# A change to a kernel

A Trainium2 kernel in Tile. Each change is traced through the code before it is run; then its result is given, and at the end why.

## The inputs

From the reference program:

~~~python
kernel_name = 'mk_sandwich_d1_jaxref_r8_e9f66d'
~~~

The reference program's inputs, by name, type and shape:

~~~text
L0_attn_x: float32 [1, 2048, 256]
L0_attn_wq_codes: float32 [256, 2048]
L0_attn_wq_scales: float32 [8, 2048]
L0_attn_bq: float32 [2048]
L0_attn_wk_codes: float32 [256, 2048]
L0_attn_wk_scales: float32 [8, 2048]
L0_attn_bk: float32 [2048]
L0_attn_wv_codes: float32 [256, 2048]
L0_attn_wv_scales: float32 [8, 2048]
L0_attn_bv: float32 [2048]
L0_attn_wo_codes: float32 [2048, 256]
L0_attn_wo_scales: float32 [64, 256]
L0_attn_bo: float32 [256]
L0_ffn_Wr: float32 [256, 8]
L0_ffn_Wg: float32 [8, 256, 176]
L0_ffn_Wu: float32 [8, 256, 176]
L0_ffn_Wd: float32 [8, 176, 256]
~~~

## The kernel

This version passes the check below.

~~~python
from contextlib import ExitStack
import concourse.bass as bass
import concourse.tile as tile
from concourse import bass_isa, mybir
from concourse.masks import make_identity
from concourse._compat import with_exitstack
F32 = mybir.dt.float32
F32R = mybir.dt.float32r
BF = mybir.dt.bfloat16
HP = mybir.dt.float16
I32 = mybir.dt.int32
U32 = mybir.dt.uint32
AF = mybir.ActivationFunctionType
ALU = mybir.AluOpType
AX = mybir.AxisListType
PSUM = bass.MemoryType.PSUM
DRAM = bass.MemoryType.DRAM
S = 2048
D = 256
NH = 16
F = NH * 128
NT = S // 128
E = 8
I = 176
EI = E * I
NCH = EI // 128
EPS = 1e-5
ISQ = 1.0 / 128.0 ** 0.5
XS = 1024.0
PS = 16384.0
POOL_COLS = 512
@with_exitstack
def sandwich(
    ctx: ExitStack,
    tc: tile.TileContext,
    x: bass.AP,
    wq_codes: bass.AP,
    wq_scales: bass.AP,
    bq: bass.AP,
    wk_codes: bass.AP,
    wk_scales: bass.AP,
    bk: bass.AP,
    wv_codes: bass.AP,
    wv_scales: bass.AP,
    bv: bass.AP,
    wo_codes: bass.AP,
    wo_scales: bass.AP,
    bo: bass.AP,
    wr: bass.AP,
    wg: bass.AP,
    wu: bass.AP,
    wd: bass.AP,
    sel: bass.AP,
    sel8: bass.AP,
    out: bass.AP,
):
    nc = tc.nc
    const = ctx.enter_context(tc.tile_pool(name="const", bufs=1))
    dram = ctx.enter_context(tc.tile_pool(name="dram", bufs=1, space=DRAM))
    ot_d = [dram.tile([128, NH, 2, 512], HP, name=f"ot_d{b}") for b in range(4)]
    nhalf = const.tile([128, 4], F32)
    nc.gpsimd.memset(nhalf, -0.5)
    bqT = const.tile([128, NH], F32)
    bkT = const.tile([128, NH], F32)
    sig = const.tile([128, 4], F32)
    def rstd_of(mv, n, pool):
        v = pool.tile([128, n], F32, name="ln_v")
        nc.vector.tensor_scalar(v, mv[:, :, 1], EPS, None, ALU.add)
        r = pool.tile([128, n], F32, name="ln_r")
        nc.gpsimd.tensor_tensor(r, v, nhalf[:, :n], ALU.pow)
        return r
    manual = ctx.enter_context(tc.manual_schedule())
    ident = const.tile([128, 128], F32)
    ident_h = const.tile([128, 128], HP)
    iota8 = const.tile([128, 8], F32)
    one3 = const.tile([3, 128], F32)
    bvT = const.tile([128, NH], F32)
    bv3 = const.tile([128, NH, 3], BF)
    crow = const.tile([128, D], F32)
    rst = const.tile([128, 2, E], F32)
    rw = const.tile([128, 2, 2, E], F32R)
    res = const.tile([128, 2, NH], F32)
    def tail_consts(i):
        if i == 0:
            nc.sync.dma_start(out=bvT, in_=bv.rearrange("(h p) -> p h", p=128))
            nc.sync.dma_start(out=crow, in_=bo.partition_broadcast(128))
            nc.sync.dma_start(out=rst, in_=wr.rearrange("(kc p) e -> p kc e", p=128))
            make_identity(nc, ident)
            nc.gpsimd.iota(iota8, [[1, 8]], base=0, channel_multiplier=0,
                           allow_small_or_imprecise_dtypes=True)
            nc.gpsimd.memset(one3, 1.0)
        else:
            nc.gpsimd.tensor_copy(ident_h, ident)
            nc.gpsimd.tensor_copy(bv3[:, :, 0], bvT)
            nc.gpsimd.tensor_tensor(res[:, 0], bvT, bv3[:, :, 0], ALU.subtract)
            nc.gpsimd.tensor_copy(bv3[:, :, 1], res[:, 0])
            nc.gpsimd.tensor_tensor(res[:, 1], res[:, 0], bv3[:, :, 1], ALU.subtract)
            nc.gpsimd.tensor_copy(bv3[:, :, 2], res[:, 1])
            nc.gpsimd.tensor_copy(rw[:, 0], rst)
            nc.gpsimd.tensor_tensor(rw[:, 1], rst, rw[:, 0].bitcast(F32), ALU.subtract)
    small = ctx.enter_context(tc.tile_pool(name="small", bufs=4))
    proj_ctx = ExitStack()
    xpool = proj_ctx.enter_context(tc.tile_pool(name="xT", bufs=1, side="right"))
    xnT = xpool.tile([128, NT, 4, 128], HP)
    wpool = proj_ctx.enter_context(tc.tile_pool(name="w", bufs=2, side="right"))
    stage = proj_ctx.enter_context(tc.tile_pool(name="stage", bufs=1, side="right"))
    W = {}
    raw = {}
    def load_w(p, which, pool, eng, sbufs=1):
        codes, scales = {
            "q": (wq_codes, wq_scales),
            "k": (wk_codes, wk_scales),
            "v": (wv_codes, wv_scales),
        }[which]
        cols = bass.ts(p, 256)
        sc = pool.tile([128, 2, 256], F32, name="st_s", bufs=sbufs)
        sv = scales.rearrange("(kc b) n -> b kc n", b=4)
        for b in range(4):
            eng.dma_start(
                out=sc[32 * b : 32 * b + 32],
                in_=sv[b : b + 1, :, cols].to_broadcast([32, 2, 256]),
            )
        cd = pool.tile([128, 2, 256], F32, name="st_c", bufs=sbufs)
        eng.dma_start(
            out=cd, in_=codes.rearrange("(kc p) n -> p kc n", p=128)[:, :, cols]
        )
        raw[(p, which)] = (sc, cd)
    def scale_s(which):
        f = sig[:, 1:2] if which == "v" else 1.0 / XS
        ps, sc, cd = raw[(0, which)]
        nc.scalar.activation(sc, ps, AF.Copy, scale=f)
        raw[(0, which)] = (sc, cd)
    def dequant(p, which):
        sc, cd = raw.pop((p, which))
        f = sig[:, 1:2] if which == "v" else 1.0 / XS
        if p > 0:
            nc.gpsimd.tensor_scalar(sc, sc, f, 1.0, ALU.mult, ALU.mult)
        w = wpool.tile([128, 2, 256], BF, name="w" + which)
        nc.gpsimd.tensor_tensor(w, cd, sc, ALU.mult)
        W[(p, which)] = w
    psS = ctx.enter_context(tc.tile_pool(name="psS", bufs=3, space=PSUM))
    psA = ctx.enter_context(tc.tile_pool(name="psA", bufs=1, space=PSUM))
    kqv = ctx.enter_context(tc.tile_pool(name="kqv", bufs=2))
    soft_ctx, pt_ctx = ExitStack(), ExitStack()
    K = {}
    Q = {}
    V = {}
    pending = []
    def flush():
        while pending:
            pending.pop(0)()
    def proj_psum(tag):
        if tag == "s":
            return psS.tile([128, 2, 512], F32, name="pjs", tag="s", bufs=3)[:, 0]
        return psA.tile([128, 512], F32, name="pj", tag=tag)
    def proj_qk(which, h, b, tag="pj"):
        w = W[(h // 2, which)]
        bias = (bqT if which == "q" else bkT)[:, h : h + 1]
        ps = proj_psum(tag)
        col = bass.ts(h % 2, 128)
        n = 0
        for kc in range(2):
            for hl in range(2):
                nc.tensor.matmul(
                    ps, w[:, kc, col], xnT[:, 4 * b : 4 * b + 4, hl * 2 + kc, :],
                    start=(n == 0), stop=(n == 3),
                )
                n += 1
        t = kqv.tile([128, 2, 512], F32R, name=which + "T", bufs=8 if which == "k" else 2)
        nc.scalar.activation(t[:, 0, :], ps, AF.Identity, bias=bias)
        pending.append(lambda: nc.vector.scalar_tensor_tensor(
            t[:, 1, :], ps, bias, t[:, 0, :].bitcast(F32), ALU.add, ALU.subtract
        ))
        (Q if which == "q" else K)[(h, b)] = t
    def proj_v(p, t0, n, tag="pj"):
        w = W[(p, "v")]
        ps = proj_psum(tag)
        for j in range(n):
            i = 0
            for kc in range(2):
                for hl in range(2):
                    nc.tensor.matmul(
                        ps[:, bass.ts(j, 256)], xnT[:, t0 + j, hl * 2 + kc, :],
                        w[:, kc, :], start=(i == 0), stop=(i == 3),
                    )
                    i += 1
        if t0 % 4 == 0:
            V[(p, t0 // 4)] = kqv.tile([128, 2, 4, 256], HP, name="v", bufs=7)
        v = V[(p, t0 // 4)]
        sl = slice(t0 % 4, t0 % 4 + n)
        psv = ps[:, : n * 256].rearrange("p (t d) -> p t d", d=256)
        nc.scalar.copy(v[:, 0, sl, :], psv)
        pending.append(lambda: nc.vector.tensor_tensor(
            v[:, 1, sl, :], psv, v[:, 0, sl, :], ALU.subtract
        ))
    with tc.tile_pool(name="start", bufs=4) as st:
        xv = x.rearrange("b (c t p) d -> p (b c) t d", p=128, t=4)
        xts = [st.tile([128, 4, D], F32, name="xt") for c in range(4)]
        s8 = st.tile([8, 2, 128], F32, bufs=1)
        smax = st.tile([128, 128], F32, bufs=1)
        sc8 = st.tile([8, 3, 256], F32, bufs=1)
        nc.scalar.dma_start(out=s8, in_=sel8)
        for c in range(4):
            nc.sync.dma_start(out=xts[c], in_=xv[:, c])
        cds = {}
        for i, (which, codes, scales) in enumerate(
            (("k", wk_codes, wk_scales), ("q", wq_codes, wq_scales), ("v", wv_codes, wv_scales))
        ):
            nc.gpsimd.dma_start(out=sc8[:, i], in_=scales[:, 0:256])
            cd = st.tile([128, 2, 256], F32, name="cd0", bufs=3)
            nc.sync.dma_start(
                out=cd, in_=codes.rearrange("(kc p) n -> p kc n", p=128)[:, :, 0:256]
            )
            cds[which] = (i, cd)
        nc.scalar.dma_start(
            out=smax, in_=wv_scales.rearrange("b (c n) -> (b c) n", n=128)
        )
        nc.sync.dma_start(out=bkT, in_=bk.rearrange("(h p) -> p h", p=128))
        nc.sync.dma_start(out=bqT, in_=bq.rearrange("(h p) -> p h", p=128))
        for which, (i, cd) in cds.items():
            ps = psS.tile([128, 2, 512], F32, name="scb", tag="s", bufs=3)
            for kc in range(2):
                nc.tensor.matmul(
                    ps[:, 0, bass.ts(kc, 256)], s8[:, kc], sc8[:, i], start=True, stop=True
                )
            sc = st.tile([128, 2, 256], F32, name="sc0", bufs=3)
            raw[(0, which)] = (ps[:, 0].rearrange("p (k n) -> p k n", k=2), sc, cd)
        sm = st.tile([128, 4], F32, bufs=1)
        mvs, rs, nbs, xns, xhls = {}, {}, {}, {}, {}
        def ln0_stats(c):
            mvs[c] = st.tile([128, 4, 2], F32, name="mv")
            bs = st.tile([128, 4, 6], F32, name="bs")
            for t in range(4):
                nc.vector.bn_stats(bs[:, t], xts[c][:, t, :])
            for t in range(4):
                nc.vector.bn_aggr(mvs[c][:, t, :], bs[:, t])
            v = st.tile([128, 4], F32, name="v0")
            nc.vector.tensor_scalar(
                v, mvs[c][:, :, 1], EPS, 1.0 / (XS * XS), ALU.add, ALU.mult
            )
            rs[c] = st.tile([128, 4], F32, name="r0")
            nc.gpsimd.tensor_tensor(rs[c], v, nhalf, ALU.pow)
        def ln0_nb(c):
            nbs[c] = st.tile([128, 4], F32, name="nb0")
            nc.vector.scalar_tensor_tensor(
                nbs[c], mvs[c][:, :, 0], -1.0, rs[c], ALU.mult, ALU.mult
            )
        def ln0_norm(c, on_act):
            xns[c] = st.tile([128, 4, D], F32, name="xn", bufs=4)
            for t in range(4):
                r = rs[c][:, t : t + 1]
                if on_act:
                    nc.scalar.activation(
                        xns[c][:, t, :], xts[c][:, t, :], AF.Identity,
                        bias=nbs[c][:, t : t + 1], scale=r,
                    )
                else:
                    nc.vector.tensor_scalar(
                        xns[c][:, t, :], xts[c][:, t, :], mvs[c][:, t, 0:1], r,
                        ALU.subtract, ALU.mult,
                    )
        def ln0_high(c, direct=False):
            xhls[c] = st.tile([128, 4, 2, D], HP, name="xhl", bufs=4)
            if not direct:
                nc.scalar.copy(xhls[c][:, :, 0, :], xns[c])
                return
            for t in range(4):
                nc.scalar.activation(
                    xhls[c][:, t, 0, :], xts[c][:, t, :], AF.Identity,
                    bias=nbs[c][:, t : t + 1], scale=rs[c][:, t : t + 1],
                )
        def ln0_low(c, eng):
            eng.tensor_tensor(
                xhls[c][:, :, 1, :], xns[c], xhls[c][:, :, 0, :], ALU.subtract
            )
            nc.sync.dma_start_transpose(
                out=xnT[:, 4 * c : 4 * c + 4].rearrange("p t j q -> p (t j) q"),
                in_=xhls[c].rearrange("p t l d -> p (t l d)"),
            )
        ln0_stats(0)
        ln0_stats(1)
        scale_s("k")
        scale_s("q")
        ln0_nb(0)
        ln0_norm(0, False)
        ln0_high(0, True)
        nc.vector.tensor_reduce(sm[:, 0:1], smax, AX.X, ALU.max)
        ln0_nb(1)
        nc.vector.tensor_scalar(sm[:, 1:2], sm[:, 0:1], 1e-30, None, ALU.max)
        nc.gpsimd.partition_all_reduce(
            sm[:, 2:3], sm[:, 1:2], 128, bass_isa.ReduceOp.max
        )
        ln0_norm(1, True)
        ln0_high(1)
        ln0_stats(2)
        dequant(0, "k")
        nc.vector.tensor_scalar(
            sm.bitcast(I32)[:, 3:4], sm.bitcast(I32)[:, 2:3], 0x7F800000, None,
            ALU.bitwise_and,
        )
        ln0_low(0, nc.vector)
        nc.vector.tensor_scalar(sig[:, 2:3], sm[:, 3:4], 0.125, None, ALU.mult)
        ln0_stats(3)
        dequant(0, "q")
        ln0_nb(2)
        ln0_high(2, True)
        nc.vector.reciprocal(sig[:, 0:1], sig[:, 2:3])
        ln0_low(1, nc.vector)
        nc.vector.tensor_scalar(sig[:, 1:2], sig[:, 0:1], 1.0 / XS, None, ALU.mult)
        ln0_nb(3)
        ln0_high(3, True)
        scale_s("v")
        ln0_norm(2, False)
        ln0_low(2, nc.vector)
        ln0_norm(3, False)
        ln0_low(3, nc.vector)
        dequant(0, "v")
        proj_qk("k", 0, 0, "s")
        proj_qk("q", 0, 0)
        flush()
        proj_qk("k", 0, 1, "s")
        flush()
        proj_v(0, 0, 2, "pv")
        proj_v(0, 2, 2)
        flush()
    pt = pt_ctx.enter_context(tc.tile_pool(name="pt", bufs=2, reuse_waits="tile"))
    soft = soft_ctx.enter_context(tc.tile_pool(name="soft", bufs=2, reuse_waits="tile"))
    PT = {}
    def scores_half(h, t, half, m):
        q = Q[(h, t // 4)]
        qc = bass.ts(t % 4, 128)
        s = psS.tile([128, 2, 512], F32, name="s")
        for j in range(2):
            k = K[(h, 2 * half + j)]
            nc.tensor.matmul(s[:, j, :], q[:, 0, qc], k[:, 0, :], start=True, stop=False)
            nc.tensor.matmul(s[:, j, :], q[:, 0, qc], k[:, 1, :], start=False, stop=False)
        for j in range(2):
            k = K[(h, 2 * half + j)]
            nc.tensor.matmul(s[:, j, :], q[:, 1, qc], k[:, 0, :], start=False, stop=True)
        nc.vector.tensor_reduce(
            m[:, half : half + 1], s.rearrange("p a b -> p (a b)"), AX.X, ALU.max
        )
        return s
    def negmax(m):
        nc.vector.tensor_scalar(
            m[:, 2:3], m[:, 0:1], m[:, 1:2], -ISQ, ALU.max, ALU.mult
        )
    def softmax(h, t, ss, m):
        p = soft.tile([128, S], F32, name="p")
        for half in range(2):
            nc.scalar.activation(
                p[:, bass.ts(half, 1024)], ss[half].rearrange("p a b -> p (a b)"),
                AF.Exp, bias=m[:, 2:3], scale=ISQ, accum_out=m[:, 3 + half : 4 + half],
            )
        return p
    def recip(m):
        nc.vector.tensor_scalar(
            m[:, 5:6], m[:, 3:4], m[:, 4:5], 1.0 / PS, ALU.add, ALU.mult
        )
        nc.vector.reciprocal(m[:, 6:7], m[:, 5:6])
    def high_part(h, t, m, p):
        ph = soft.tile([128, S], HP, name="ph", bufs=3)
        nc.scalar.activation(ph, p, AF.Copy, scale=m[:, 6:7])
        if t % 4 == 0:
            PT[(h, t // 4)] = pt.tile([128, 4, 32, 128], HP, name="pt")
        nc.sync.dma_start_transpose(
            out=PT[(h, t // 4)][:, t % 4, 0:16, :], in_=ph
        )
        return ph
    CV = S - POOL_COLS
    def low_part(h, t, m, p, ph):
        pl = soft.tile([128, S], HP, name="pl")
        nc.vector.scalar_tensor_tensor(
            pl[:, :CV], p[:, :CV], m[:, 6:7], ph[:, :CV], ALU.mult, ALU.subtract
        )
        if CV < S:
            pr = soft.tile([128, POOL_COLS], F32, name="pr", bufs=1)
            nc.gpsimd.tensor_scalar(pr, p[:, CV:], m[:, 6:7], 1.0, ALU.mult, ALU.mult)
            nc.gpsimd.tensor_tensor(pl[:, CV:], pr, ph[:, CV:], ALU.subtract)
        nc.sync.dma_start_transpose(
            out=PT[(h, t // 4)][:, t % 4, 16:32, :], in_=pl
        )
    pvps = {}
    def pv_part(h, b, c0, c1):
        d = PT[(h, b)]
        if c0 == 0:
            pvps[(h, b)] = psA.tile([128, 512], F32, name="pv")
        ps = pvps[(h, b)]
        dc = bass.ts(h % 2, 128)
        for c in range(c0, c1):
            v = V[(h // 2, c // 4)]
            vh, vl = v[:, 0, c % 4, dc], v[:, 1, c % 4, dc]
            nc.tensor.matmul(ps, vh, d[:, :, c, :], start=(c == 0), stop=False)
            nc.tensor.matmul(ps, vh, d[:, :, 16 + c, :], start=False, stop=False)
            nc.tensor.matmul(ps, vl, d[:, :, c, :], start=False, stop=(c == 15))
        if c1 == 16:
            if (h, b) == (NH - 1, 3):
                o = kqv.tile([128, 2, 512], HP, name="o_last", tag="v", bufs=7)
            else:
                o = soft.tile([128, 2, 512], HP, name="o", bufs=1)
            nc.scalar.activation(o[:, 0, :], ps, AF.Copy, scale=1.0 / PS)
            nc.vector.scalar_tensor_tensor(
                o[:, 1, :], ps, 1.0 / PS, o[:, 0, :], ALU.mult, ALU.subtract
            )
            nc.gpsimd.dma_start(out=ot_d[b][:, h], in_=o)
    QK = {0: ("q", 0, 1), 2: ("k", 1, 0), 4: ("q", 0, 2), 6: ("k", 1, 1),
          8: ("q", 0, 3), 10: ("k", 1, 2), 12: ("q", 1, 0), 14: ("k", 1, 3)}
    def fill(h, t):
        p = h // 2
        if h == 0 and t < 6:
            proj_v(0, 4 + 2 * t, 2, "pv")
        if t in QK:
            kind, dh, b = QK[t]
            if h + dh < NH:
                proj_qk(kind, h + dh, b)
        elif h % 2 == 0:
            if t in (3, 5) and h > 0:
                proj_v(p, 12 + (t - 3) // 2, 1)
            elif t == 7 and h > 0:
                proj_v(p, 14, 2)
            elif t >= 9 and p + 1 < NH // 2:
                proj_v(p + 1, (t - 9) // 2, 1)
        elif p + 1 < NH // 2:
            proj_v(p + 1, 4 + t // 2, 1)
    def pv_unit(u):
        n, e = divmod(u - PVLAG, 8)
        if 0 <= n < 4 * NH:
            pv_part(n // 4, n % 4, 2 * e, 2 * e + 2)
    wo = []
    so = wo_scales.rearrange("(h b) n -> b h n", b=4)
    co = wo_codes.rearrange("(h p) n -> p h n", p=128)
    wo_raw = {}
    def load_wo(j, pool, tags, bufs):
        hs = slice(2 * j, 2 * j + 2)
        sc = pool.tile([128, 2, D], F32, name="wos", tag=tags[0], bufs=bufs)
        for b in range(4):
            nc.scalar.dma_start(
                out=sc[32 * b : 32 * b + 32],
                in_=so[b : b + 1, hs].to_broadcast([32, 2, D]),
            )
        cd = pool.tile([128, 2, D], F32, name="woc", tag=tags[1], bufs=bufs)
        nc.sync.dma_start(out=cd, in_=co[:, hs])
        wo_raw[j] = (sc, cd)
    def dequant_wo(j):
        sc, cd = wo_raw.pop(j)
        if j % 4 == 0:
            wo.append(kqv.tile([128, 8, D], BF, name="wo", tag="v", bufs=7))
        hs = slice(2 * (j % 4), 2 * (j % 4) + 2)
        nc.gpsimd.tensor_tensor(wo[j // 4][:, hs], cd, sc, ALU.mult)
    def bias_row():
        pb = psA.tile([128, 512], F32, name="pb", tag="pj")
        for h in range(NH):
            nc.tensor.matmul(
                pb[:3, :D], bv3[:, h, :], wo[h // 8][:, h % 8, :],
                start=(h == 0), stop=(h == NH - 1),
            )
        b3 = small.tile([3, D], F32, name="b3", bufs=1)
        nc.scalar.copy(b3, pb[:3, :D])
        return b3
    def bias_row2(b3):
        pb2 = psA.tile([128, 512], F32, name="pb2", tag="pj")
        nc.tensor.matmul(pb2[:, :D], one3, b3, start=True, stop=True)
        nc.vector.tensor_tensor(crow, pb2[:, :D], crow, ALU.add)
    def split_piece(dst, stg, on_pool):
        nc.scalar.copy(dst[0], stg)
        eng = nc.gpsimd if on_pool else nc.vector
        eng.tensor_tensor(dst[1], stg, dst[0].bitcast(F32), ALU.subtract)
    gu_raw = {}
    def load_gu(src, i, pool, tag, bufs, eng=None):
        kc, eh = divmod(i, 2)
        stg = pool.tile([128, 4, I], F32, name="gu_raw", tag=tag, bufs=bufs)
        (eng or nc.sync).dma_start(
            out=stg,
            in_=src.rearrange("e (kc p) i -> kc p e i", p=128)[kc][:, 4 * eh : 4 * eh + 4],
        )
        return stg
    def split_gu(dst, i, stg, on_pool):
        kc, eh = divmod(i, 2)
        cs = slice(4 * I * eh, 4 * I * eh + 4 * I)
        split_piece(
            (dst[:, 0, kc, cs], dst[:, 1, kc, cs]),
            stg.rearrange("p e i -> p (e i)"), on_pool,
        )
    OIN = {}
    def load_oi(b, half, j, tag="kT"):
        oi = kqv.tile(
            [128, 4, 2, 256], HP, name="oi", tag=tag, bufs={"kT": 8, "v": 7, "qT": 2}[tag]
        )
        nc.sync.dma_start(
            out=oi, in_=ot_d[b][:, 4 * j : 4 * j + 4, :, bass.ts(half, 256)]
        )
        OIN[(b, half, j)] = oi
    PVLAG = 13
    NS = NH * NT
    prev = None
    gw = selt = None
    gst = {}
    WO_LOAD = (0, 2, 4, 6, 8)
    WG_LOAD = (7, 9, 10, 11)
    def late(t):
        nonlocal gw, selt
        if t in WO_LOAD:
            load_wo(3 + WO_LOAD.index(t), kqv, ("kT", "kT"), 8)
        if t - 1 in WO_LOAD:
            dequant_wo(3 + WO_LOAD.index(t - 1))
        if t == 13:
            bias_row2(gst.pop("b3"))
        if t == 12:
            gst["b3"] = bias_row()
        if t == 9:
            proj_ctx.close()
            rp = ctx.enter_context(tc.tile_pool(name="gw", bufs=1, side="right"))
            gw = rp.tile([128, 2, 2, EI], F32R)
            selt = rp.tile([16, EI], HP)
            nc.sync.dma_start(out=selt, in_=sel)
        if 10 <= t < 14:
            split_gu(gw, t - 10, gst.pop(t - 10), True)
        if t in WG_LOAD:
            i = WG_LOAD.index(t)
            gst[i] = load_gu(wg, i, kqv, "kT", 8)
        if t == 9:
            load_oi(0, 1, 0, "v")
        if 11 <= t < 15:
            load_oi(0, 0, t - 11)
        if t == 15:
            load_oi(0, 1, 1, "qT")
    X1 = {}
    XV = x.rearrange("b (c t p) d -> p (b c) t d", p=128, t=4)
    defer = False
    for g in range(NS + 2):
        h, t = divmod(g, NT)
        live = g < NS
        if live:
            if t in (0, 3, 6) and h % 2 == 0 and h + 2 < NH:
                load_w(h // 2 + 1, "vkq"[t // 3], stage, nc.sync)
            m = small.tile([128, 8], F32, name="m", bufs=6)
            s0 = scores_half(h, t, 0, m)
            if g == 0:
                proj_qk("k", 0, 2)
                proj_qk("k", 0, 3, "pv")
                flush()
        if g == NS:
            load_oi(0, 1, 2)
            load_oi(0, 1, 3)
        if prev is not None:
            recip(prev[2])
        flush()
        if defer:
            pv_unit(2 * g - 1)
            defer = False
        pv_unit(2 * g)
        if prev is not None:
            hl = high_part(*prev)
        if live:
            s1 = scores_half(h, t, 1, m)
            negmax(m)
            p = softmax(h, t, (s0, s1), m)
        first = live and (2 * g + 1 - PVLAG) % 8 == 0
        if not first:
            pv_unit(2 * g + 1)
        if prev is not None:
            low_part(*prev, hl)
        if live:
            fill(h, t)
        if first and h == NH - 1:
            defer = True
        elif first:
            pv_unit(2 * g + 1)
        if live:
            prev = (h, t, m, p)
        else:
            prev = None
        if h % 2 == 0 and t in (2, 5, 8) and h + 2 < NH:
            dequant(h // 2 + 1, "vkq"[t // 3])
        if h == 0 and t in (8, 9):
            tail_consts(t - 8)
        if h == NH - 2 and t in (7, 10, 13):
            load_wo((t - 7) // 3, stage, ("st_s", "st_c"), 1)
        if h == NH - 2 and t in (9, 12, 15):
            dequant_wo((t - 9) // 3)
        if h == NH - 1:
            late(t)
        if g == NS:
            X1[0] = kqv.tile([128, 4, D], F32, name="x1_0", tag="kT", bufs=8)
            nc.sync.dma_start(out=X1[0], in_=XV[:, 0])
    UEND = 2 * (NS + 2)
    AT, MV, XT, CT = {}, {}, {}, {}
    OPS = {}
    def aux_psum(shape, dtype, name, tag):
        if tag == "s":
            return psS.tile(shape, dtype, name=name + "_s", tag="s", bufs=3)
        return psA.tile(shape, dtype, name=name, tag=tag)
    def op_mm(b, half, js, tag="pj"):
        if js[0] == 0:
            if half == 0:
                AT[b] = kqv.tile([128, 4, D], F32, name="at", tag="qT", bufs=2)
                MV[b] = small.tile([128, 4, 2], F32, name="mv")
            OPS[(b, half)] = aux_psum([128, 2, D], F32, "op", tag)
        ps = OPS[(b, half)]
        for j in js:
            oi = OIN.pop((b, half, j))
            for t in range(2):
                for hh in range(4):
                    for hl in range(2):
                        nc.tensor.matmul(
                            ps[:, t], oi[:, hh, hl, bass.ts(t, 128)],
                            wo[j // 2][:, 4 * (j % 2) + hh, :],
                            start=(j == 0 and t == 0 and hh == 0 and hl == 0),
                            stop=(j == 3 and t == 1 and hh == 3 and hl == 1),
                        )
        if js[-1] == 3:
            at = AT[b]
            tt = slice(2 * half, 2 * half + 2)
            nc.vector.scalar_tensor_tensor(
                at[:, tt], ps, sig[:, 2:3],
                crow.unsqueeze(1).to_broadcast([128, 2, D]), ALU.mult, ALU.add,
            )
            stats(at, MV[b], 2 * half, 2 * half + 2)
    def op_pass(b, half, tag="pj"):
        op_mm(b, half, (0, 1, 2, 3), tag)
    def stats(src, mv, t0, t1):
        bs = small.tile([128, 4, 6], F32, name="bs")
        for t in range(t0, t1):
            nc.vector.bn_stats(bs[:, t], src[:, t, :])
        for t in range(t0, t1):
            nc.vector.bn_aggr(mv[:, t, :], bs[:, t])
    def norm(dst, src, mv, r):
        for t in range(4):
            nc.vector.tensor_scalar(
                dst[:, t, :], src[:, t, :], mv[:, t, 0:1], r[:, t : t + 1],
                ALU.subtract, ALU.mult,
            )
    R1, R2, MV2 = {}, {}, {}
    def ln_a(b):
        R1[b] = rstd_of(MV[b], 4, small)
    def ln_b1(b):
        norm(AT[b], AT[b], MV[b], R1[b])
        nc.vector.tensor_tensor(X1[b], AT[b], X1[b], ALU.add)
    def ln_b2(b):
        MV2[b] = small.tile([128, 4, 2], F32, name="mv2")
        stats(X1[b], MV2[b], 0, 4)
        R2[b] = rstd_of(MV2[b], 4, small)
    def ln_c(b):
        norm(AT[b], X1[b], MV2[b], R2[b])
    def tr(b, kc, tag="pj"):
        xn = AT[b]
        if kc == 0:
            XT[b] = tl.tile([128, 2, 2, 512], F32R, name="xT", bufs=2)
        xT = XT[b]
        ps = aux_psum([128, 512], F32, "trp", tag)
        for t in range(4):
            nc.tensor.transpose(ps[:, bass.ts(t, 128)], xn[:, t, bass.ts(kc, 128)], ident)
        nc.scalar.copy(xT[:, 0, kc], ps)
        nc.vector.tensor_tensor(xT[:, 1, kc], ps, xT[:, 0, kc].bitcast(F32), ALU.subtract)
    LGT, LG, CHL = {}, {}, {}
    def router_a(b, tag="pj"):
        xT = XT[b]
        ps = aux_psum([8, 512], F32, "rp", tag)
        n = 0
        for kc in range(2):
            for a, w in ((0, 0), (1, 0), (0, 1)):
                nc.tensor.matmul(
                    ps, rw[:, w, kc, :], xT[:, a, kc, :], start=(n == 0), stop=(n == 5)
                )
                n += 1
        LGT[b] = tl.tile([8, 512], F32, name="lgT", tag="sg", bufs=3)
        nc.scalar.copy(LGT[b], ps)
    def router_b(b, tag="pj"):
        ps = aux_psum([128, 4, 8], F32, "lgp", tag)
        for t in range(4):
            nc.tensor.transpose(ps[:, t], LGT[b][:, bass.ts(t, 128)], ident[:8, :8])
        lg = small.tile([128, 4, 8], F32, name="lg", bufs=1)
        nc.vector.tensor_copy(lg, ps)
        mx = small.tile([128, 4, 8], F32, name="mx", bufs=1)
        ix = small.tile([128, 4, 8], U32, name="ix", bufs=1)
        for t in range(4):
            nc.vector.max(mx[:, t, :], lg[:, t, :])
        for t in range(4):
            nc.vector.max_index(ix[:, t, :], mx[:, t, :], lg[:, t, :])
        d12 = small.tile([128, 4, 2], F32, name="d12", bufs=1)
        nc.vector.tensor_tensor(d12[:, :, 0], mx[:, :, 0], mx[:, :, 1], ALU.subtract)
        nc.vector.tensor_tensor(d12[:, :, 1], mx[:, :, 1], mx[:, :, 0], ALU.subtract)
        w12 = small.tile([128, 4, 2], F32, name="w12", bufs=1)
        nc.scalar.activation(w12, d12, AF.Sigmoid)
        ixf = small.tile([128, 4, 2], F32, name="ixf", bufs=1)
        nc.vector.tensor_copy(ixf, ix[:, :, 0:2])
        LG[b] = (ixf, w12)
    def router_c(b):
        ixf, w12 = LG.pop(b)
        cw = small.tile([128, 2, 4, 8], F32, name="cw", bufs=1)
        chl = small.tile([128, 4, 16], HP, name="chl", bufs=1)
        sh = [128, 2, 4, 8]
        io = iota8.unsqueeze(1).unsqueeze(1).to_broadcast(sh)
        nc.vector.tensor_tensor(
            cw, io, ixf.rearrange("p t j -> p j t").unsqueeze(3).to_broadcast(sh),
            ALU.is_equal,
        )
        nc.vector.tensor_tensor(
            cw, cw, w12.rearrange("p t j -> p j t").unsqueeze(3).to_broadcast(sh), ALU.mult
        )
        nc.vector.tensor_tensor(cw[:, 0], cw[:, 0], cw[:, 1], ALU.add)
        nc.vector.tensor_scalar(cw[:, 1], cw[:, 0], 4096.0, None, ALU.mult)
        nc.vector.tensor_copy(chl[:, :, 0:8], cw[:, 1])
        nc.vector.tensor_tensor(chl[:, :, 8:16], cw[:, 1], chl[:, :, 0:8], ALU.subtract)
        CHL[b] = chl
    def router_d(b):
        chl = CHL.pop(b)
        pc = psA.tile([16, 512], HP, name="pct", tag="pj")
        for t in range(4):
            nc.tensor.transpose(pc[:, bass.ts(t, 128)], chl[:, t, :], ident_h)
        CT[b] = small.tile([16, 512], HP, name="cT", bufs=2)
        nc.scalar.copy(CT[b], pc)
    HS, DPS = {}, {}
    def gate_up(b, c, between=None):
        cs = bass.ts(c, 128)
        xT = XT[b]
        ps = psS.tile([128, 2, 512], F32, name="gup", tag="s", bufs=3)
        for i, w in enumerate((gw, uw)):
            n = 0
            for kc in range(2):
                for a, wl in ((0, 0), (1, 0), (0, 1)):
                    nc.tensor.matmul(
                        ps[:, i], w[:, wl, kc, cs], xT[:, a, kc, :],
                        start=(n == 0), stop=(n == 5),
                    )
                    n += 1
            if i == 0 and between is not None:
                between()
        pc = psA.tile([128, 512], F32, name="cps", tag="pv")
        nc.tensor.matmul(pc, selt[:, cs], CT[b], start=True, stop=True)
        sg = tl.tile([128, 512], F32, name="sg", bufs=3)
        cu = tl.tile([128, 512], F32, name="cu", bufs=2)
        hh = tl.tile([128, 2, 512], F32R, name="hh", bufs=3)
        ends = b == 3 and c >= NCH - 2
        parts = 2 if b == 3 and c == NCH - 1 else 1
        def low(f):
            fs = bass.ts(f, 512 // parts)
            nc.scalar.copy(hh[:, 0, fs], sg[:, fs])
            (nc.vector if ends else nc.gpsimd).tensor_tensor(
                hh[:, 1, fs], sg[:, fs], hh[:, 0, fs].bitcast(F32), ALU.subtract
            )
        for f in range(parts):
            fs = bass.ts(f, 512 // parts)
            nc.scalar.activation(sg[:, fs], ps[:, 0, fs], AF.Sigmoid)
            nc.scalar.copy(cu[:, fs], pc[:, fs])
            nc.vector.tensor_tensor(sg[:, fs], sg[:, fs], ps[:, 0, fs], ALU.mult)
            nc.vector.tensor_tensor(cu[:, fs], cu[:, fs], ps[:, 1, fs], ALU.mult)
            if f > 0:
                low(f - 1)
            nc.vector.tensor_tensor(sg[:, fs], sg[:, fs], cu[:, fs], ALU.mult)
        low(parts - 1)
        HS[(b, c)] = hh
    def down(b, c):
        hh = HS.pop((b, c))
        if c == 0:
            two = psS.tile([128, 4, D], F32, name="dps", tag="s", bufs=3)
            one = psA.tile([128, 2, D], F32, name="dpa", tag="pj") if b == 3 else two
            DPS[b] = (one, two)
        for t in range(4):
            dps = DPS[b][t // 2]
            tc_ = bass.ts(t, 128)
            for i, (a, w) in enumerate(((0, 0), (0, 1), (1, 0))):
                nc.tensor.matmul(
                    dps[:, t, :], hh[:, a, tc_], dw[:, w, c],
                    start=(c == 0 and t % 2 == 0 and i == 0),
                    stop=(c == NCH - 1 and t % 2 == 1 and i == 2),
                )
    YT = {}
    def fin0(b):
        y = kqv.tile([128, 4, D], F32, name="y", tag="v", bufs=7)
        nc.scalar.copy(y, DPS.pop(b)[1])
        YT[b] = y
    MV3, R3 = {}, {}
    def fin1(b):
        MV3[b] = small.tile([128, 4, 2], F32, name="mv3")
        stats(YT[b], MV3[b], 0, 4)
        R3[b] = rstd_of(MV3[b], 4, small)
    def fin2(b):
        y = YT[b]
        norm(y, y, MV3[b], R3[b])
        nc.vector.tensor_tensor(y, y, X1[b], ALU.add)
        nc.sync.dma_start(
            out=OV[:, b], in_=y
        )
    def loads(b):
        for half in range(2):
            for j in range(4):
                load_oi(b, half, j)
    def fin_last(b):
        y = kqv.tile([128, 4, D], F32, name="y", tag="v", bufs=7)
        mv = small.tile([128, 4, 2], F32, name="mv3")
        r = []
        for half, dps in enumerate(DPS[b]):
            t0 = 2 * half
            stats(dps, mv, t0, t0 + 2)
            r.append(rstd_of(mv[:, t0 : t0 + 2], 2, small))
        nb = small.tile([128, 2], F32, name="nb", bufs=1)
        for t in range(2):
            nc.vector.tensor_scalar(
                y[:, t, :], DPS[b][0][:, t, :], mv[:, t, 0:1], r[0][:, t : t + 1],
                ALU.subtract, ALU.mult,
            )
        nc.vector.scalar_tensor_tensor(
            nb, mv[:, 2:4, 0], -1.0, r[1], ALU.mult, ALU.mult
        )
        for t in range(2):
            nc.scalar.activation(
                y[:, 2 + t, :], DPS[b][1][:, 2 + t, :], AF.Identity,
                bias=nb[:, t : t + 1], scale=r[1][:, t : t + 1],
            )
        for half in range(2):
            ts_ = slice(2 * half, 2 * half + 2)
            nc.vector.tensor_tensor(y[:, ts_], y[:, ts_], X1[b][:, ts_], ALU.add)
            nc.sync.dma_start(out=OV[:, b, ts_], in_=y[:, ts_])
    OV = out.rearrange("b (c t p) d -> p (b c) t d", p=128, t=4)
    pv_unit(UEND)
    soft_ctx.close()
    nc.scalar.activation(sig[:, 3:4], sig[:, 2:3], AF.Sigmoid)
    uwp = ctx.enter_context(tc.tile_pool(name="uw", bufs=1, side="right", reuse_waits="tile"))
    ust = [load_gu(wu, i, uwp, "raw", 2) for i in range(2)]
    uw = uwp.tile([128, 2, 2, EI], F32R)
    for j in range(4):
        load_oi(1, 0, j)
    op_pass(0, 0, "s")
    op_pass(0, 1, "s")
    ln_a(0)
    ln_b1(0)
    for i in range(2):
        split_gu(uw, i, ust[i], False)
        ust.append(load_gu(wu, i + 2, uwp, "raw", 2))
    for j in range(4):
        load_oi(1, 1, j)
    ln_b2(0)
    for u in range(UEND + 1, UEND + 9):
        pv_unit(u)
    for i in range(2, 4):
        split_gu(uw, i, ust[i], True)
    ln_c(0)
    pt_ctx.close()
    tl = ctx.enter_context(tc.tile_pool(name="tl", bufs=1, reuse_waits="tile"))
    dw = tl.tile([128, 2, NCH, D], F32R)
    dsrc = wd.rearrange("e i d -> (e i) d").rearrange("(c p) d -> p c d", p=128)
    def load_d(c0):
        stg = uwp.tile([128, 4, D], F32, name="draw", tag="raw", bufs=2)
        c1 = min(c0 + 4, NCH)
        nc.sync.dma_start(out=stg[:, : c1 - c0], in_=dsrc[:, c0:c1])
        return stg, c0, c1
    def split_d(stg, c0, c1):
        split_piece((dw[:, 0, c0:c1], dw[:, 1, c0:c1]), stg[:, : c1 - c0], True)
    for b in range(1, 4):
        X1[b] = tl.tile([128, 4, D], F32, name=f"x1_{b}")
        nc.sync.dma_start(out=X1[b], in_=XV[:, b])
    d0, d1 = load_d(0), load_d(4)
    op_mm(1, 0, (0, 1), "s")
    tr(0, 0, "s")
    tr(0, 1, "s")
    op_mm(1, 0, (2, 3), "s")
    router_a(0)
    op_mm(1, 1, (0, 1), "s")
    router_b(0)
    split_d(*d0)
    router_c(0)
    split_d(*d1)
    op_mm(1, 1, (2, 3), "s")
    ln_a(1)
    d2 = load_d(8)
    PREP = {
        0: [ln_c],
        1: [lambda b: tr(b, 0)],
        2: [lambda b: tr(b, 1)],
        3: [router_a],
        4: [router_b],
        5: [router_c],
        6: [router_d],
    }
    PREP2 = {
        5: [lambda b: op_pass(b, 0)],
        7: [lambda b: op_pass(b, 1)],
        8: [ln_a],
        9: [ln_b1],
        10: [ln_b2],
    }
    FIRST = {
        0: [lambda: ln_b1(1)],
        1: [lambda: ln_b2(1)],
        2: [lambda: ln_c(1), lambda: split_d(*d2), lambda: op_pass(2,0)],
        3: [lambda: op_pass(2,1), lambda: loads(3)],
        4: [lambda: tr(1,0)],
        5: [lambda: tr(1,1)],
        6: [lambda: router_a(1)],
        7: [lambda: router_b(1)],
        8: [lambda: router_c(1), lambda: ln_a(2)],
        9: [lambda: router_d(1), lambda: ln_b1(2)],
        10: [lambda: ln_b2(2)],
    }
    FIN = {2: fin1, 3: fin2}
    loads(2)
    for q in range(4 * NCH + 2):
        b, c = divmod(q, NCH)
        if b < 4:
            gate_up(b, c, (lambda: router_d(0)) if q == 0 else None)
        if q >= 2:
            pb, pc_ = divmod(q - 2, NCH)
            down(pb, pc_)
            if pc_ == NCH - 1 and pb < 3:
                fin0(pb)
        if b == 0:
            for f in FIRST.get(c, []):
                f()
        elif b < 3:
            for f in PREP.get(c, []):
                f(b + 1)
        if b == 1:
            for f in PREP2.get(c, []):
                f(b + 2)
        if 0 < b < 4 and c in FIN:
            FIN[c](b - 1)
    fin_last(3)
_INS = [
    "L0_attn_x", "L0_attn_wq_codes", "L0_attn_wq_scales", "L0_attn_bq",
    "L0_attn_wk_codes", "L0_attn_wk_scales", "L0_attn_bk",
    "L0_attn_wv_codes", "L0_attn_wv_scales", "L0_attn_bv",
    "L0_attn_wo_codes", "L0_attn_wo_scales", "L0_attn_bo",
    "L0_ffn_Wr", "L0_ffn_Wg", "L0_ffn_Wu", "L0_ffn_Wd",
]
def kernel(**inputs):
    import numpy as np
    import concourse.bacc as bacc
    from concourse.bass_utils import run_bass_kernel_spmd
    nc = bacc.Bacc("TRN2", target_bir_lowering=False, num_devices=1)
    arrays, args = {}, []
    def add(name, a):
        a = np.ascontiguousarray(a)
        arrays[name] = a
        args.append(
            nc.dram_tensor(name, a.shape, mybir.dt.from_np(a.dtype), kind="ExternalInput").ap()
        )
    for name in _INS:
        add(f"in_{name}", inputs[name])
    sel = np.zeros((16, EI), np.float16)
    for e in range(E):
        sel[e, e * I : (e + 1) * I] = 2.0 ** -12
        sel[8 + e, e * I : (e + 1) * I] = 2.0 ** -12
    add("const_sel", sel)
    sel8 = np.zeros((8, 2, 128), np.float32)
    for kc in range(2):
        for p in range(128):
            sel8[4 * kc + p // 32, kc, p] = 1.0
    add("const_sel8", sel8)
    args.append(nc.dram_tensor("out_0", (1, S, D), F32, kind="ExternalOutput").ap())
    with tile.TileContext(nc) as tc:
        sandwich(tc, *args)
    r = run_bass_kernel_spmd(nc, [arrays], core_ids=[0])
    return r.results[0]["out_0"]
~~~

## The check

Each version is built for the chip and then run in the instruction-level simulator with its race detector on. The run must end, and the outputs must be finite and agree with the reference within bounds. A version can fail by a data race, a semaphore race, a deadlock, NaN or inf, wrong values, a read of memory that it has not written, or a refusal by the build. The simulator fills memory that was never written with NaN and refuses most reads of bytes that still belong to an earlier tile. Tile gives a tile its slot at its first write; tiles of one tag take their slots in the order in which the code first writes them, while other ready work may be reordered; a deadlock over slots is found when the kernel is built. The race detector takes semaphore waits and drains, with what follows from them, as order. Queue order serves between TensorE's matmuls and transposes, except in the row-tile case below; on another engine it does not order a compute instruction's write after an earlier compute instruction's read, whatever the distance. It also counts as data races, when nothing orders them, two engines on one PSUM bank and 32-partition quadrant, reads included; two matmuls from different row tiles of one tiling mode into one bank and quadrant; and two Pool instructions in which different Q7 cores both read or both write the same 16 partitions, the cores being counted from each operand's start partition. A wait on an engine's compute instruction covers its earlier compute instructions. Most reads of SBUF or PSUM bytes last written under another tensor's name are refused, padding included.

## Change 1, to the kernel above

~~~diff
--- before.py
+++ after.py
@@ -490,7 +490,7 @@
             out=oi, in_=ot_d[b][:, 4 * j : 4 * j + 4, :, bass.ts(half, 256)]
         )
         OIN[(b, half, j)] = oi
-    PVLAG = 13
+    PVLAG = 10
     NS = NH * NT
     prev = None
     gw = selt = None
~~~

### Trace

1. The diff has one hunk: `PVLAG = 13` becomes `PVLAG = 10`. It is read in `pv_unit` (`divmod(u - PVLAG, 8)`) and in the main loop (`first = live and (2 * g + 1 - PVLAG) % 8 == 0`). Places touched: the issue point of every `pv_part`, the `PT` tiles (tag "pt", 2 slots), the V tiles, the PSUM tag "pv" in `psA` (1 slot), tile `o`, `defer`, and the units left over after the loop.

2. Unit timing. Group n starts at u = 8n + 10, which is `pv_unit(2 * g)` at g = 4n + 5, and ends at u = 8n + 17, the odd unit of g = 4n + 8. Formerly the start was u = 8n + 13, the odd unit of g = 4n + 6. Since 2g + 1 - 10 is always odd, `first` is never true, and `defer` stays False. Each odd unit is therefore issued once, before `low_part`.

3. Is `PT` complete before group n reads it? Its last row tile is g = 4n + 3, whose `high_part` and `low_part` run at g = 4n + 4. Group n first reads `d[:, :, c, :]` and `d[:, :, 16 + c, :]` at g = 4n + 5. For n = 0 the writes are at g = 1..4 and the read at g = 5. The last group, n = 63, has its last writes at g = 256 and its first read at g = 257. The read follows the writes in the code, so the dependency is recorded.

4. Reuse of `PT`: group n + 2 takes its slot at g = 4n + 9, and group n has finished at g = 4n + 8. Two slots suffice, with more margin than before.

5. Are the V chunks written in time? For h = 0, `fill` issues `proj_v(0, 4 + 2 * t, 2, "pv")` for t = 0..5, so chunks 14 and 15 are made at g = 5. Group 0 reads them at e = 7, u = 17, g = 8. For later even h, chunks 12, 13 and 14-15 come at t = 3, 5, 7, and e = 6, 7 read at t = 8. Code order is right in both cases.

6. Who else uses tag "pv" in `psA`? That pool has `bufs=1`, and `proj_psum("pv")` returns `psA.tile([128, 512], F32, name="pj", tag=tag)`. `pv_part` takes `psA.tile([128, 512], F32, name="pv")`, whose tag is also "pv". One slot serves both. The question is whether an early projection now falls inside a group's accumulation.

7. Iteration g = 5 by hand. `pv_unit(10)` gives n = 0, e = 0, so `pvps[(0, 0)]` is created and first written with `start=(c == 0)`. `pv_unit(11)` adds chunks 2 and 3. Then `fill(0, 5)` meets `if h == 0 and t < 6` and runs `proj_v(0, 14, 2, "pv")`, which needs the same slot. The accumulator is still live: its chunks run through u = 17 at g = 8, where `if c1 == 16` evacuates it to `o`.

8. With 13, group 0 began at u = 13, g = 6, after the last "pv" projection at g = 5. In g = 0..4 of the new version no group is active, so g = 5 is the only collision.

9. Can reordering dissolve it? First writes of one tag keep the code's order, so the projection of chunks 14-15 must wait for the release of `pvps[(0, 0)]`. That release needs `pv_part(0, 0, 14, 16)`, which reads `v[:, 0, c % 4, dc]` and `v[:, 1, c % 4, dc]` of `V[(0, 3)]` at chunks 14 and 15. Those bytes are written only from the waiting projection. Even apart from TensorE order, the dependency is a true cycle: slot, evacuation, V chunk, projection, slot.

10. Could the spare PSUM help? `psS` holds 3 tiles of 2 banks and `psA` two tags of one bank, 6 + 2 = 8 banks, and tag "pv" is limited to one slot anyway.

11. Tail units: the loop covers u up to 515, then `pv_unit(UEND)` is 516 and the following loop covers 517..524. Group 63 spans 514..521, and units past that give n = 64, which the range test rejects. `load_oi(0, 0, 3)` at h = 15, t = 14 needs group 60, finished at g = 248. Nothing is lost there.

12. Weighing: the only fault is the single "pv" slot at g = 5, and it is certain on every schedule. No space or operand limit changes, and no race is met first. The forecast is a deadlock over slots, found while the kernel is built.

Verdict before the run: it deadlocks (chance of passing: 3 in 100).

### Result

The version deadlocked.

~~~text
DeadlockException: Deadlock detected!
Tile pj_633 (needed by I-634, InstMatmult from kernel.py::182) is waiting for a slot of tag 'pv' of pool 'psA' (bufs=1); all of that tag's slots are held by pv_598.
If the tiles on a line above must be live at the same time, raise bufs= for their tag or give some of them another tag.
  line 951, in kernel: with tile.TileContext(nc) as tc:
~~~

## Trying a fix

Steps 7 and 9 found this fault. In the message `pj_633` is the projection of chunks 14-15 from `fill(0, 5)`, stopped at I-634; the holder `pv_598` is group 0's accumulator. The projection needs the idle tag "pj", which keeps `PVLAG = 10`.

~~~diff
--- before.py
+++ after.py
@@ -409,5 +409,5 @@
         p = h // 2
         if h == 0 and t < 6:
-            proj_v(0, 4 + 2 * t, 2, "pv")
+            proj_v(0, 4 + 2 * t, 2, "pv" if t < 5 else "pj")
         if t in QK:
             kind, dh, b = QK[t]
~~~

At g = 5 no other projection runs, since 5 is not in `QK`. The "pj" tile of g = 4 is finished by the `flush()` of g = 5, and the new one by that of g = 6, before its `fill`. The "pv" tile of g = 4 is likewise drained before `pv_unit(10)`. No bank is added. The remaining risk is a later slot conflict of tag "v"; `V[(p, 0)]` is last read at t = 1, before `V[(p + 1, 3)]` at t = 3. Chance of passing: 93 in 100.

The patched version passed the check.

The run confirms that the slot cycle is gone and that nothing behind it fails in the simulator; the patched version was not run on a chip. It does not single out the forecast's reasoning about tag "v". The patch cures the fault and keeps the whole change: only the projection at g = 5 moves to "pj", with no order added against the accumulator. A later start, after g = 5, would be another place to mend, at the cost of part of the shorter lag.

## Why change 1 failed

Tile gives a slot of a tag to a new tile only after the last use of its holder, and first writes of one tag keep the order of the code. A deadlock follows when the holder's last use needs the waiting tile's data and the tag has no other slot. Both are rules of Tile, and the message states the held slot. Before the change, `PVLAG = 13` kept group 0 behind the last "pv" projection, so the one slot served both in turn.

On a chip. The build stops while the instructions are being ordered, so no program exists and nothing reaches a chip.

The trace in hindsight. The forecast was right. Step 7 decided it, by placing group 0's first unit before `fill(0, 5)` in the same iteration, and step 9 showed that the wait is a true cycle. The failing build agrees with step 9 that reordering does not dissolve it. Step 8's claim that g = 5 is the only collision holds by the code: the "pv" projections inside the loop are at g = 0 for `proj_qk("k", 0, 3, "pv")` and g = 0 to 5 for `proj_v`. The patched version moves just the one at g = 5 and passes, which bears that out.

To carry over. When a lag or start offset of a software pipeline is shortened, list every other user of the accumulator's single-slot tag and check that none falls between the accumulator's first write and its evacuation, above all a producer of data which that accumulation still has to read.
